# A change to a kernel

A Trainium2 kernel in raw Bass. Each change is traced through the code before it is run; then its result is given, and at the end why.

## The inputs

From the reference program:

~~~python
kernel_name = 'mk_prb_d1_jaxref_r4_eb16c9'
_drawn_inputs = setup_inputs
def setup_inputs(seed: int=0):
    np.random.seed(seed)
    _w = jnp.asarray
    def _L0_attn_setup():
        import jax, jax.numpy as jnp
        import numpy as np
        D_MODEL = 256
        STATE_DIM = 64
        BATCH = 4
        SEQ_LEN = 1024
        key = jax.random.key(seed)
        k_u, k_B, k_C = jax.random.split(key, 3)
        u = jax.random.normal(k_u, (BATCH, SEQ_LEN, D_MODEL), dtype=jnp.float32)
        log_lambda = jnp.linspace(2.94, 4.6, STATE_DIM, dtype=jnp.float32)
        B_w = jax.random.normal(k_B, (STATE_DIM, D_MODEL), dtype=jnp.float32) / np.sqrt(D_MODEL)
        C_w = jax.random.normal(k_C, (D_MODEL, STATE_DIM), dtype=jnp.float32) / np.sqrt(STATE_DIM)
        D = jnp.ones((D_MODEL,), dtype=jnp.float32)
        return {'u': u, 'log_lambda': log_lambda, 'B_w': B_w, 'C_w': C_w, 'D': D}
    _L0_attn_in = _L0_attn_setup()
    def _L0_ffn_setup():
        import jax, jax.numpy as jnp
        import numpy as np
        B, S, D, E, F = (4, 512, 256, 8, 1024)
        MIN_CAPACITY = 4
        def _make_waff():
            g = D // E
            scale = E / D
            w = np.zeros((E, D), np.float32)
            for i in range(E):
                w[i, i * g:(i + 1) * g] = scale
            return jnp.asarray(w)
        key = jax.random.key(seed)
        ks = jax.random.split(key, 6)
        inputs = jax.random.normal(ks[0], (B, S, D), dtype=jnp.float32)
        W1 = jax.random.normal(ks[1], (E, D, F), dtype=jnp.float32) * (1.0 / np.sqrt(D))
        b1 = jnp.zeros((E, F), dtype=jnp.float32)
        W2 = jax.random.normal(ks[2], (E, F, D), dtype=jnp.float32) * (1.0 / np.sqrt(F))
        b2 = jnp.zeros((E, D), dtype=jnp.float32)
        return {'inputs': inputs, 'waff': _make_waff(), 'W1': W1, 'b1': b1, 'W2': W2, 'b2': b2, 'affinity_threshold': jnp.float32(0.5)}
    _L0_ffn_in = _L0_ffn_setup()
    _d = {'L0_attn_u': _L0_attn_in['u'], 'L0_attn_log_lambda': _L0_attn_in['log_lambda'], 'L0_attn_B_w': _L0_attn_in['B_w'], 'L0_attn_C_w': _L0_attn_in['C_w'], 'L0_attn_D': _L0_attn_in['D'], 'L0_ffn_waff': _L0_ffn_in['waff'], 'L0_ffn_W1': _L0_ffn_in['W1'], 'L0_ffn_b1': _L0_ffn_in['b1'], 'L0_ffn_W2': _L0_ffn_in['W2'], 'L0_ffn_b2': _L0_ffn_in['b2'], 'L0_ffn_affinity_threshold': _L0_ffn_in['affinity_threshold']}
    _x0 = _d['L0_attn_u']
    _d['L0_attn_u'] = jax.random.normal(jax.random.fold_in(jax.random.key(seed), 1), (16, 512, 256), dtype=_x0.dtype)
    del _x0
    return _d
def setup_inputs(seed=0):
    import zlib
    import numpy as np
    out = dict(_drawn_inputs(seed))
    spreads = {'L0_attn_D': (1.0, 0.2), 'L0_ffn_b1': (0.0, 0.302), 'L0_ffn_b2': (0.0, 0.1)}
    factors = {}
    for name, (base, spread) in spreads.items():
        noise = np.random.default_rng([zlib.crc32(name.encode()), seed]).standard_normal(out[name].shape)
        drawn = base * np.exp(spread * noise) if base else spread * noise
        out[name] = jnp.asarray(drawn.astype(out[name].dtype))
    for name, factor in factors.items():
        out[name] = (out[name] * factor).astype(out[name].dtype)
    return out
~~~

## The kernel

This version passes the check below. Parts that the changes do not touch are left out, as marked.

~~~python
import concourse.bass as bass
from concourse import mybir
from contextlib import ExitStack
F32 = mybir.dt.float32
F16 = mybir.dt.float16
I32 = mybir.dt.int32
ACT = mybir.ActivationFunctionType
ALU = mybir.AluOpType
AX = mybir.AxisListType
P = 128
def moe_ssm_kernel(nc, u, log_lambda, B_w, C_w, D_w, waff, W1, b1, W2, b2, threshold, out, xn_dram, base_dram, num_dram):
    B, S, D = u.shape
    N = B_w.shape[0]
    E, _, F = W1.shape
    Q = S // P
    T = B * Q
    TE = T * E
    TOKENS = B * S
    K = D // P
    C = F // P
    W = 2 * P
    NT = TOKENS // W + E - 1
    NS = 2 * NT
    PAIRS = B // 2
    UW = K * F
    NE = N + E
    QD = Q * D
# ... lines 28 to 31 left out
    UNITS = 2 * E
    LATE = 4
    EARLY = UNITS - LATE
# ... lines 35 to 42 left out
    with ExitStack() as ctx:
# ... lines 44 to 47 left out
        def part(t, off, n):
            return t[:, off:off + n]
        area = sb("area", 4 * E * UW // 2)
        ring = sb("ring", 4 * UW)
        work = sb("work", 10 * QD)
# ... lines 53 to 61 left out
        c_bc = sb("c_bc", D)
# ... lines 63 to 66 left out
        small = sb("small", 96)
# ... lines 68 to 71 left out
        tmp_i = sb("tmp_i", 2 * E, I32)
# ... lines 73 to 86 left out
        idx_x = sb("idx_x", 8, I32)
# ... lines 88 to 104 left out
        TG = T // 4
        PLANE = TG * NS // 2
        lo16 = [part(area, (UNITS - 4) * UW + n * TG * P // 2, TG * P // 2).bitcast(F16).rearrange("p (t l) -> p t l", l=P)
# ... lines 108 to 114 left out
        g_bc = part(work, 4 * QD, E * D)
        o = 4 * QD + E * D
        a_rows, eq_rows, key_hi, oh, aff, rden = [part(work, o + n * TE, TE) for n in range(6)]
        planes = [part(area, plane_at + n * PLANE, PLANE) for n in range(3)] + [part(work, o + 4 * TE, PLANE)]
        planes = [x.bitcast(F16).rearrange("p (t j) -> p t j", j=NS) for x in planes]
# ... lines 120 to 124 left out
        def twice(x):
            return x.bitcast(F16).rearrange("p (t two) -> p t two", two=2)
        hi16, low16, mtok16 = twice(hi_f), twice(lo_f), twice(mtok)
        kept_tok = rowmax
        o += 7 * T
        mask_slot = part(work, o, NS)
        idx_all = part(work, o + NS, NS).bitcast(I32)
        o += 2 * NS
        assert o <= 10 * QD
        scan_e, pos4, gap, pick = [part(work, n * TE, TE) for n in range(4)]
        pos_i, hi_i, lo_i = [part(work, 2 * TE + n * T, T).bitcast(I32) for n in range(3)]
        tcmp = part(work, 3 * TE, NT * E)
        key_i = part(work, 3 * TE, TE).bitcast(I32)
        stats = aff[:, 0:T * 6]
# ... lines 139 to 147 stand in the diff
        st_b = ring[0:N, o:o + D]
        st_c = ring[:, o + D:o + D + K * N].rearrange("p (k n) -> p k n", k=K)
        st_w = ring[0:E, o + 2 * D:o + 3 * D]
# ... lines 151 to 155 left out
        h32 = part(ring, 0, HW)
        hpar = [part(ring, HW, HW), part(ring, 2 * HW, HW)]
        hhi = [x[:, 0:HW // 2].bitcast(F16) for x in hpar]
        hlo = [x[:, HW // 2:HW].bitcast(F16) for x in hpar]
        yr = [part(ring, 3 * HW + n * 2 * D, 2 * D) for n in range(2)]
        og = [part(ring, 3 * HW + (2 + n) * 2 * D, 2 * D) for n in range(2)]
        bg = [part(work, n * 2 * D, 2 * D) for n in range(2)]
# ... lines 163 to 171 left out
        ps_num = psum("ps_num", TE)
        ps_g = psum("ps_g", TE)
# ... lines 174 to 178 left out
        ps_x = [ps_num, ps_g]
        ps_o = ps_bu
        s = {n: sem(n) for n in (
            "p_early", "p_late", "consts", "pe_const", "dve_const", "act_const", "lam_exp",
            "x_in0", "x_in1", "x_in2", "x_in3", "x_in4", "x_in5", "x_in6", "x_in7", "x_in8",
            "w_in0", "w_in1", "w_in2", "w_in3", "w_late0", "w_late1",
            "ve_ok", "std", "rstd_ok", "xn_ok", "xt_ok", "xt_out", "bu_ok", "scan_ok", "num_ok", "y_ok", "dx_ok", "base_ok",
            "xn_out0", "xn_out1", "xn_out2", "xn_out3", "xn_out4", "xn_out5", "xn_out6", "xn_out7",
# ... lines 187 to 193 stand in the diff
            "f_xt", "f_xhi", "f_xlo", "f_h", "f_gelu", "f_hhi", "f_hlo", "f_y", "f_yr", "f_ym", "f_o")}
        def zero_out(i):
            return [ps_t[:, S:S + 2 * D], ps_g[:, 0:2 * D], ps_bu0[:, 0:2 * D], ps_bu1[:, 0:2 * D]][i]
# ... lines 197 to 200 left out
        def wait(eng, sm, v):
            if not (isinstance(v, int) and v <= 0):
                eng.wait_ge(sm, v)
# ... lines 204 to 207 left out
        SUMS = (1, 2, 3, 4, 6, 7, 8, 9, 10, 11, 12, 14)
        HIGHS = (3, 4, 5, 6, 7, 8, 9, 11, 12, 13, 14, 15)
        def xn_free(eng, i):
            eng.wait_ge(xn_out[i], 16)
            eng.wait_ge(s["dx_ok"], 2 * (2 * i + 2))
            eng.wait_ge(s["xt_ok"], K * (2 * i + 2))
        def home_free(eng, n):
            if n >= EARLY:
                eng.wait_ge(s["kept_inv"], 1)
# ... lines 217 to 221 left out
        def _(sp):
            def u_in(i):
                sp.dma_start(xu_cols(i).rearrange("p (b c) -> p b c", b=2), u_v[:, 2 * i:2 * i + 2, :]).then_inc(s[f"x_in{i + 1}"], 16)
            def raw_in(n):
                e, w = unit(n)
                if n == 14:
                    sp.wait_ge(s["wsum_ok"], EARLY)
                    sp.wait_ge(s["wscale_ok"], EARLY)
                elif n == 15:
                    sp.wait_ge(base_out[7], 16)
                elif n >= 4:
                    sp.wait_ge(s["wlo_ok"], n - 3)
                    wait(sp, s["g_pe"], n - 4 - E + 1)
                if w == 0:
                    sp.dma_start(raw_at(n).rearrange("p (k f) -> p k f", k=K), w1_v[e]).then_inc(w_in[n % 4], 16)
                else:
                    sp.dma_start(raw_at(n).rearrange("p (c d) -> p c d", c=C), w2_v[e]).then_inc(w_in[n % 4], 16)
            def xn_store(i):
                sp.wait_ge(s["xn_ok"], 2 * i + 2)
                sp.dma_start(xn_v[:, 2 * i:2 * i + 2, :], xn_cols(i).rearrange("p (b c) -> p b c", b=2)).then_inc(xn_out[i], 16)
            def base_store(i):
                sp.wait_ge(s["base_ok"], 2 * i + 2)
                sp.dma_start(base_v[:, 2 * i:2 * i + 2, :], xu_cols(i).rearrange("p (b c) -> p b c", b=2)).then_inc(base_out[i], 16)
            for b in range(2):
                sp.dma_start(xu_(b), u_v[:, b, :]).then_inc(s[f"x_in{b}"], 16)
# ... lines 247 to 257 left out
            sp.wait_ge(s["pe_const"], 2)
            sp.wait_ge(s["consts"], 2)
            raw_in(3)
            sp.wait_ge(s["bmax_ok"], 1)
            sp.dma_start(bmax_rows.rearrange("a (p e) -> (a p) e", e=E), bmax[:, 0:E]).then_inc(s["bmax_out"], 16)
            xn_store(1)
            base_store(0)
            sp.wait_ge(s["bmax_out"], 16)
            sp.dma_start(b1_all, bmax_rows.rearrange("a c -> (a c)").partition_broadcast(P)).then_inc(s["bmax_in"], 16)
            xn_store(2)
            raw_in(4)
            base_store(1)
            raw_in(5)
            xn_store(3)
            raw_in(6)
            base_store(2)
            raw_in(7)
            xn_store(4)
            raw_in(8)
            base_store(3)
            raw_in(9)
            xn_store(5)
            raw_in(10)
            base_store(4)
            xn_store(6)
# ... lines 283 to 300 stand in the diff
            g = nc.gpsimd
            link_n = [0]
            def link(ins):
                link_n[0] += 1
                ins.then_inc(s["r_pool"], 1)
                pool.wait_ge(s["r_pool"], link_n[0])
# ... lines 307 to 323 left out
            def gate(before):
                wait(pool, s["gates"], before)
                g.tensor_tensor(cnt[:, 5:6], ones[:, 0:1], ones[:, 0:1], ALU.add).then_inc(s["gates"], 1)
            pool.wait_ge(s["p_late"], 4 * 16)
            for b in range(B):
                pool.wait_ge(s["xn_ok"], b + 1)
                wait(pool, s["dx_ok"], 2 * b)
                pieces = [slice(q * D, (q + 1) * D) for q in range(Q)]
                for x in pieces:
                    last = g.tensor_tensor(dxn[:, x], xn_(b)[:, x], d_bc[:], ALU.mult)
                last.then_inc(s["dx_ok"], 1)
                pool.wait_ge(s["dx_ok"], 2 * b + 1)
# ... lines 336 to 341 stand in the diff
            for p in range(2):
                g.memset(xg[p], 0.0).then_inc(s["cleared"], 1)
            pool.wait_ge(s["low_ok"], 1)
            pool.wait_ge(s["hi_found"], 1)
            g.tensor_scalar(search[:, 4:5], search[:, 0:1], -1.0, None, ALU.mult)
# ... lines 347 to 356 stand in the diff
            bound = pool.to_reg(TOKENS - 1)
            def is_tile(j):
                return not isinstance(j, int) or 0 <= j < NT
# ... lines 360 to 374 stand in the diff
                    gate(gate_no)
                    gate_no = gate_no + 1
                if is_tile(t_base):
                    g.tensor_copy(idx_b[:, 2 * rb:2 * rb + 2], idx_all[:, bass.ds(t_base * 2, 2)]).then_inc(s["ib"], 1)
                if is_tile(t_out):
                    for h in range(2):
                        g.indirect_dma_start(out=out_rows,
                                             out_offset=bass.IndirectOffsetOnAxis(
                                                 ap=idx_b[:, 2 * ro + h:2 * ro + h + 1], axis=0),
                                             in_=og[ro % 2][:, h * D:(h + 1) * D], in_offset=None,
                                             bounds_check=bound, oob_is_err=False).then_inc(sc[ro % 2], 16)
                if is_tile(t_base):
                    pool.wait_ge(s["ib"], t_base + 1)
                    gate(gate_no)
                    gate_no = gate_no + 1
                    for h in range(2):
                        g.indirect_dma_start(out=bg[rb % 2][:, h * D:(h + 1) * D], out_offset=None, in_=base_dram,
                                             in_offset=bass.IndirectOffsetOnAxis(
                                                 ap=idx_b[:, 2 * rb + h:2 * rb + h + 1], axis=0),
                                             bounds_check=bound, oob_is_err=False).then_inc(gb[rb % 2], 16)
                return gate_no
            def step(m, r, gate_no):
                if is_tile(m):
                    gate_no = rows_in(m, r, gate_no)
                return out_and_base(m - 5, m - 3, (r + 3) % 4, (r + 1) % 4, gate_no)
# ... lines 400 to 407 stand in the diff
                g.memset(bg[p], 0.0).then_inc(s["cleared"], 1)
            pool.wait_ge(s["cleared"], 4)
            gates = out_and_base(-2, 0, 2, 0, gates)
# ... lines 411 to 426 left out
        def _(act):
# ... lines 428 to 446 left out
                last.then_inc(s["xn_ok"], 1)
            def turned(b):
                for k in range(K):
# ... lines 450 to 467 stand in the diff
            normal(1)
            turned(0)
            act.wait_ge(s["p_early"], 4 * 16)
            a.activation(lam[0:N, 1:2], lam[0:N, 0:1], ACT.Exp, scale=-1.0).then_inc(s["lam_exp"], 1)
            for b in range(B):
                if b % 2 == 0 and b // 2 + 1 < PAIRS:
                    deviation(b // 2 + 1)
                if b + 1 < B:
                    turned(b + 1)
                if b + 2 < B:
                    normal(b + 2)
                if b == 1:
                    act.wait_ge(s["b1_ok"], 1)
                    a.activation(small[:, 0:E], ps_g[:, 0:E], ACT.Sqrt).then_inc(s["act_const"], 1)
                    a.activation(gelu_b[:, :], b1t[:, :], ACT.Gelu).then_inc(s["gelu_ok"], 1)
                if b == 13:
                    act.wait_ge(s["xnorm_ok"], 1)
                    a.activation(sq0, xnorm, ACT.Sqrt).then_inc(s["xroot_ok"], 1)
# ... lines 486 to 492 stand in the diff
            act.wait_ge(s["rows_t"], 1)
            a.copy(a_rows, ps_t[:, 0:S]).then_inc(s["rows_ok"], 1)
# ... lines 495 to 500 stand in the diff
                chain[0] += 1
                ins.then_inc(s["search"], 1)
# ... lines 503 to 513 left out
            def second_half(n):
                if n == 4:
                    split_x(0, 0)
# ... lines 517 to 523 stand in the diff
                    zero_rows(3)
                if n == 7:
                    step(1, 1)
                if n == 10:
                    step(2, 0)
            def split_x(j, p):
                act.wait_ge(s["f_xt"], j + 1)
                if not (isinstance(j, int) and j < 2):
# ... lines 532 to 534 left out
            def hidden(j, between=None):
                e = act.value_load(tile_expert[0:1, bass.ds(j, 1)], min_val=0, max_val=E - 1)
                for qt in range(4):
                    act.wait_ge(s["f_h"], j * 4 + (1 + qt))
                    if not (isinstance(j, int) and j < 1):
                        act.wait_ge(s["f_hlo"], (j - 1) * 4 + (1 + qt))
                    for c in range(qt * CQ, (qt + 1) * CQ):
                        ins = a.activation(h32[:, c * W:(c + 1) * W], ps_h[qt][:, c % CQ * W:(c % CQ + 1) * W], ACT.Gelu,
                                           bias=b1t[:, bass.ds(e * C + c, 1)], scale=inv_in[:, bass.ds(e, 1)])
                    ins.then_inc(s["f_gelu"], 1)
                    if qt == 1 and between:
                        between()
# ... lines 547 to 553 stand in the diff
                    split_x(j + 1, 1 - p)
                    hidden(j)
                if isinstance(j, int) and 4 <= j < 4 + LATE:
                    n = EARLY + j - 4
                    act.wait_ge(s[f"w_late{n % 2}"], 16 * ((n - EARLY) // 2 + 1))
                    high_part(n, late_at(n))
            act.wait_ge(s["key_hi_ok"], 1)
            find(key_hi, 14, s["hi_found"], None)
            act.wait_ge(s["key_lo_ok"], 1)
            find(key_hi, 16, s["lo_found"], second_half)
# ... lines 564 to 570 left out
        def _(pe):
            t = nc.tensor
            pe.wait_ge(s["consts"], 1)
            def turn(b):
                pe.wait_ge(s["xn_ok"], b + 1)
                for k in range(K):
                    wait(pe, s["xt_out"], K * (b - 1) + k + 1)
# ... lines 578 to 590 left out
            def states_in(b):
                pe.wait_ge(s["xt_out"], K * (b + 1))
                wait(pe, s["scan_ok"], b - 1)
# ... lines 594 to 602 left out
            def states_out(b):
                pe.wait_ge(s["scan_ok"], b + 1)
                wait(pe, s["base_ok"], b)
# ... lines 606 to 616 left out
            def bound(n, dst):
                return t.matmul(dst, wsum[:, n:n + 1].to_broadcast([P, P]), ident[:], start=True, stop=True)
            pe.wait_ge(s["dve_const"], 1)
            for b in range(B):
# ... lines 621 to 629 left out
                if b - 1 in SUMS:
                    n = SUMS.index(b - 1)
                    pe.wait_ge(s["wsum_ok"], n + 1)
                    pe.wait_ge(s["dve_const"], 2)
                    wait(pe, s["wscale_ok"], n)
                    bound(n, ps_g[:, 0:P]).then_inc(s["bound_ok"], 1)
            def zero_row(e):
                n = E + e
                pe.wait_ge(w_in[n % 4], 16 * (n // 4 + 1))
                pe.wait_ge(s["gelu_ok"], 1)
                if e == 2:
                    pe.wait_ge(s["wscale_ok"], EARLY)
                if e == 4:
                    pe.wait_ge(s["counts_used"], 1)
# ... lines 644 to 647 left out
                last.then_inc(s["g_pe"], 1)
# ... lines 649 to 651 left out
            pe.wait_ge(s["aff_ok"], 1)
            pe.wait_ge(s["xt_out"], K * B)
            for q in range(Q):
                last = t.transpose(every_q(ps_t[:, 0:S], q), aff[:, q * P:(q + 1) * P], ident[:])
            last.then_inc(s["rows_t"], 1)
            pe.wait_ge(s["affsum_ok"], 1)
            t.matmul(ps_num[:, AFF_AT:AFF_AT + 1], ones[:], small[:, 16:17], start=True, stop=True).then_inc(s["aff_t"], 1)
            states_out(B - 2)
            zero_row(2)
            def tokens_of(g):
                pe.wait_ge(s["places_ok"], g + 1)
                pe.wait_ge(s["exp_ok"], 1)
# ... lines 664 to 667 left out
            pe.wait_ge(s["oh_ok"], 1)
            pe.wait_ge(s["consts"], 2)
            pe.wait_ge(s["scan_ok"], B)
            t.matmul(ps_bu0[:, 0:E], tri16[:], rc16[:], start=True, stop=True)
            t.matmul(ps_bu1[:, 0:E], ones16[:], rc16[:], start=True, stop=True).then_inc(s["counts_ok"], 1)
            states_out(B - 1)
# ... lines 674 to 681 left out
            def kept_rows():
                pe.wait_ge(s["kept_ok"], 1)
                for q in range(Q):
                    last = t.transpose(ps_num[:, q * P:(q + 1) * P], every_q(eq_rows, q), ident[:])
                last.then_inc(s["kept_t"], 1)
            def late_bounds():
                pe.wait_ge(s["wsum_ok"], UNITS)
                for n in range(EARLY, UNITS):
                    last = bound(n, ps_num[:, (n - EARLY) * P:(n - EARLY + 1) * P])
                last.then_inc(s["bound_ok"], 1)
# ... lines 692 to 698 stand in the diff
                pe.wait_ge(gx[p], k * 32 + 32)
                if not (isinstance(j, int) and j < 2):
                    pe.wait_ge(s["f_xlo"], j - 1)
                for kk in range(K):
                    for h in range(2):
                        last = t.transpose(ps_x[p][:, kk * W + h * P:kk * W + (h + 1) * P],
                                           xg[p][:, h * D + kk * P:h * D + (kk + 1) * P], ident[:])
                last.then_inc(s["f_xt"], 1)
            def up_weights(j):
                e = pe.value_load(tile_expert[0:1, bass.ds(j, 1)], min_val=0, max_val=E - 1)
                return pe.snap(e * (2 * UW))
            def up(j, p, w0, between=None):
                pe.wait_ge(s["f_xlo"], j + 1)
                for qt in range(4):
                    if not (isinstance(j, int) and j < 1):
# ... lines 714 to 725 left out
            def down(j, p):
# ... lines 727 to 730 left out
                if isinstance(j, int) and j < E:
                    pe.wait_ge(s["wlo_ok"], E + j + 1)
                if isinstance(j, int) and j < 2:
                    pe.wait_ge(s["g_out"], 3 + j)
                for h in range(2):
                    for c in range(C):
                        if h == 0 and c % CQ == 0:
                            pe.wait_ge(s["f_hlo"], j * 4 + (1 + c // CQ))
                        wh = area16[:, bass.ds(w0 + c * D, D)]
                        wl = area16[:, bass.ds(w0 + (UW + c * D), D)]
# ... lines 741 to 746 left out
                last.then_inc(s["f_y"], 1)
            pe.wait_ge(s["idx_ok"], 1)
            pe.wait_ge(s["tiles_ok"], 1)
# ... lines 750 to 756 stand in the diff
                    pe.wait_ge(s["base_ok"], B)
                    pe.wait_ge(s["g_out"], 1)
                    def second_rows():
                        pe.wait_ge(s["g_out"], 2)
                        rows_t(1, 1, 0)
# ... lines 762 to 779 stand in the diff
            for j in range(PEEL):
                step(j, j % 2, j // 2)
            with pe.Fori(PEEL // 2, NT // 2) as i:
# ... lines 783 to 788 left out
        def _(dve):
            v = nc.vector
            link_n = [0]
            def link(ins):
                link_n[0] += 1
                ins.then_inc(s["dve_chain"], 1)
                dve.wait_ge(s["dve_chain"], link_n[0])
# ... lines 796 to 824 left out
            def states(b):
                dve.wait_ge(s["bu_ok"], b + 1)
                wait(dve, s["y_ok"], b - 1)
                v.tensor_tensor_scan(hs[b % 2][0:NE, :], lam_c[0:NE, :].to_broadcast([NE, S]), ps_bu[b % 2][0:NE, :], 0.0,
                                     ALU.mult, ALU.add).then_inc(s["scan_ok"], 1)
            def add_y(b):
                dve.wait_ge(s["y_ok"], b + 1)
                dve.wait_ge(s["dx_ok"], 2 * b + 2)
                v.tensor_tensor(xu_(b), ps_y[:, :], xu_(b), ALU.add).then_inc(s["base_ok"], 1)
            def scale_from(n, count, sums):
                m, ex = wmax[:, n:n + count], exps[:, n:n + count]
                link(v.tensor_reduce(m, sums.rearrange("p (n c) -> p n c", c=P), AX.X, ALU.max))
                link(v.tensor_scalar(ex, m.bitcast(I32), 23, None, ALU.logical_shift_right))
                link(v.tensor_scalar(ex, ex, -1.0, 268.0, ALU.mult, ALU.add))
                link(v.tensor_scalar(ex, ex, 250.0, 4.0, ALU.min, ALU.max))
                v.tensor_scalar(scale_w[:, n:n + count].bitcast(I32), ex, 23, None,
                                ALU.logical_shift_left).then_inc(s["wscale_ok"], 1)
            def weight_scales(n):
                dve.wait_ge(s["bound_ok"], n + 1)
                scale_from(n, 1, ps_g[:, 0:P])
            def late_scales():
                dve.wait_ge(s["bound_ok"], EARLY + 1)
                scale_from(EARLY, LATE, ps_num[:, 0:LATE * P])
            def low_part(n, src):
                e, w = unit(n)
                dve.wait_ge(s["whi_ok"], n + 1)
# ... lines 851 to 857 stand in the diff
                v.tensor_reduce(wsum[:, n:n + 1], raw_at(n), AX.X, ALU.max, apply_absolute_value=True).then_inc(s["wsum_ok"], 1)
            def te(x):
                return x.rearrange("p (t e) -> p t e", e=E)
            def et(x):
                return x.rearrange("p (e t) -> p t e", e=E)
            def bt_(x):
                return x.rearrange("p (t a) -> p t a", a=1).to_broadcast([P, T, E])
            def be_(x):
                return x.rearrange("p (a e) -> p a e", a=1).to_broadcast([P, T, E])
# ... lines 867 to 882 left out
            def setup():
                dve.wait_ge(s["pe_const"], 2)
                v.tensor_copy(c_bc[:, :], ps_g[:, 128:128 + D])
                v.tensor_copy(b1t[:, :], ps_g[:, 384:384 + E * C]).then_inc(s["b1_ok"], 1)
# ... lines 887 to 889 left out
            def w_norms():
# ... lines 891 to 893 left out
                v.tensor_tensor(small[:, 32:40], small[:, 24:32], ps_g[:, 0:E], ALU.mult).then_inc(s["dve_const"], 1)
# ... lines 895 to 897 left out
            def square_norms():
                var = mv[:, :].rearrange("p (b q m) -> p b q m", q=Q, m=2)[:, :, :, 1]
                link(v.tensor_tensor(newt[:, :], rstd[:, :], rstd[:, :], ALU.mult))
                v.tensor_tensor(xnorm.rearrange("p (q b) -> p b q", q=Q), newt[:, :].rearrange("p (b q) -> p b q", q=Q), var,
                                ALU.mult).then_inc(s["xnorm_ok"], 1)
            def norms():
                dve.wait_ge(s["xroot_ok"], 1)
                dve.wait_ge(s["xnorm_ok"], 1)
# ... lines 906 to 915 left out
            order, first = small[:, 40:48], small[:, 81:85]
            for b in range(B):
# ... lines 918 to 934 left out
                if b - 1 in HIGHS and HIGHS.index(b - 1) < 10:
                    low_part(HIGHS.index(b - 1), raw_at(HIGHS.index(b - 1)))
# ... lines 937 to 940 left out
                if b == 8:
                    dve.wait_ge(s["bmax_in"], 16)
                    v.tensor_reduce(bmax[:, E:2 * E], b1_all.rearrange("a (p e) -> a e p", e=E), AX.X, ALU.max).then_inc(s["bmax_used"], 1)
                if b == 14:
                    norms()
                    denominators()
            dve.wait_ge(s["num_ok"], B)
            v.tensor_tensor(aff, ps_num[:, 0:TE], rden, ALU.mult).then_inc(s["aff_ok"], 1)
# ... lines 949 to 969 stand in the diff
            link(v.tensor_scalar(small[:, 18:19], cap, -2.0, float(S + 1), ALU.mult, ALU.add))
            link(v.scalar_tensor_tensor(out=kth, in0=small[:, 18:19], scalar=kneg, in1=cap, op0=ALU.mult, op1=ALU.add))
            v.tensor_scalar(search[:, 3:4], kth, -2.0, float(S + 1), ALU.mult, ALU.add)
# ... lines 973 to 975 left out
            v.tensor_copy(key_hi, key_i).then_inc(s["key_hi_ok"], 1)
            link(v.tensor_tensor(et(oh), be_(order), bt_(best), ALU.is_equal))
            link(v.tensor_tensor_scan(scan_e, ones[:, 0:1].to_broadcast([P, TE]), oh, 0.0, ALU.mult, ALU.add))
            so_far = scan_e.rearrange("p (e t) -> p e t", e=E)[:, :, T - 1]
            v.tensor_copy(rc16[:], so_far).then_inc(s["oh_ok"], 1)
            add_y(B - 2)
# ... lines 982 to 984 left out
            dve.wait_ge(s["counts_ok"], 1)
# ... lines 986 to 996 left out
            v.scalar_tensor_tensor(out=adj, in0=adj, scalar=float(W), in1=n_e, op0=ALU.mult, op1=ALU.add).then_inc(s["counts_used"], 1)
            dve.wait_ge(s["counts_used"], 1)
# ... lines 999 to 1015 left out
            def places(g):
# ... lines 1017 to 1021 left out
                if g == 3:
                    dve.wait_ge(s["rows_t"], 1)
                    dve.wait_ge(s["affsum_ok"], 1)
# ... lines 1025 to 1044 left out
            v.tensor_copy(idx_all, iv).then_inc(s["idx_ok"], 1)
# ... lines 1046 to 1051 left out
            v.tensor_copy(tile_expert[:, :], te_f).then_inc(s["tiles_ok"], 1)
            def kept():
                dve.wait_ge(s["lo_found"], 1)
                thr = small[:, 26:27]
                thr = small[:, 57:58]
                link(v.tensor_copy(bits[:, 0:1], search[:, 4:5]))
                link(v.tensor_scalar(search[:, 5:6], search[:, 0:1], -1.0, None, ALU.mult))
                link(v.tensor_copy(bits[:, 1:2], search[:, 5:6]))
                link(v.tensor_scalar(bits[:, 2:3], bits[:, 0:1], 16, None, ALU.logical_shift_left))
                link(v.tensor_tensor(bits[:, 3:4], bits[:, 2:3], bits[:, 1:2], ALU.bitwise_or))
                link(v.tensor_tensor(thr, bits[:, 3:4].bitcast(F32), sign, ALU.mult))
                gt, run = gap, pick
                link(v.tensor_scalar(gt, a_rows, thr, 0.0, ALU.is_gt, ALU.add, accum_out=cnt[:, 3:4]))
                link(v.tensor_tensor(small[:, 58:59], cap, cnt[:, 3:4], ALU.subtract))
                link(v.tensor_scalar(eq_rows, a_rows, thr, None, ALU.is_equal))
                link(v.tensor_tensor_scan(run, ones[:, 0:1].to_broadcast([P, S]), eq_rows, 0.0, ALU.mult, ALU.add))
                link(v.scalar_tensor_tensor(out=eq_rows, in0=run, scalar=small[:, 58:59], in1=eq_rows,
                                            op0=ALU.is_le, op1=ALU.mult))
                v.tensor_tensor(eq_rows, eq_rows, gt, ALU.add).then_inc(s["kept_ok"], 1)
            def kept_places():
                dve.wait_ge(s["kept_t"], 1)
                v.tensor_tensor(te(gap), te(ps_num[:, 0:S]), et(oh), ALU.mult).then_inc(s["kept_read"], 1)
                dve.wait_ge(s["kept_read"], 1)
                link(v.tensor_reduce(kept_tok.rearrange("p (b q) -> p q b", q=Q), gap.rearrange("p (q b e) -> p q b e", q=Q, e=E),
                                     AX.X, ALU.add))
                link(v.tensor_copy(mtok16, both(kept_tok)))
                dve.wait_ge(s["plane_used"], 4)
                for i in range(4):
                    last = v.tensor_tensor(pairs(planes[i]), pairs(planes[i]), of(mtok16[:, i * TG:(i + 1) * TG, :], NS), ALU.mult)
                last.then_inc(s["slots_ok"], 1)
# ... lines 1082 to 1088 stand in the diff
                link(v.tensor_scalar(tmp_i[:, 0:E], tmp_i[:, 0:E], 1.0, None, ALU.max))
                v.tensor_scalar(inv_in[:, :].bitcast(I32), tmp_i[:, 0:E], 23, None, ALU.logical_shift_left).then_inc(s["scales_ok"], 1)
                dve.wait_ge(s["scales_ok"], 1)
                link(v.scalar_tensor_tensor(out=small[:, 48:56], in0=inv_in[:, :], scalar=float(D) * 2.0 ** 15 * XS,
                                            in1=bmax[:, E:2 * E], op0=ALU.mult, op1=ALU.add))
                power_of_two(h_scale[:, :], small[:, 48:56], E, exp_h[:, :])
            def out_scales(e0, e1, scaled):
                dve.wait_ge(s["wscale_ok"], scaled)
                t_ = tmp_i[:, e0:e1]
                link(v.scalar_tensor_tensor(out=t_, in0=exps[:, E + e0:E + e1], scalar=-1.0, in1=exp_h[:, e0:e1],
                                            op0=ALU.mult, op1=ALU.subtract))
# ... lines 1100 to 1104 left out
            def x_low(j, p):
                dve.wait_ge(s["f_xhi"], j + 1)
                v.scalar_tensor_tensor(out=xlo[p].rearrange("p k t -> p (k t)"), in0=ps_x[p][:, 0:K * W], scalar=XS,
                                       in1=xhi[p].rearrange("p k t -> p (k t)"), op0=ALU.mult,
                                       op1=ALU.subtract).then_inc(s["f_xlo"], 1)
            def h_parts(j, p):
                e = dve.value_load(tile_expert[0:1, bass.ds(j, 1)], min_val=0, max_val=E - 1)
                for qt in range(4):
                    cs = slice(qt * QW, (qt + 1) * QW)
                    dve.wait_ge(s["f_gelu"], j * 4 + (1 + qt))
                    if qt == 0 and not (isinstance(j, int) and j < 2):
                        dve.wait_ge(s["f_y"], j - 1)
                    v.tensor_scalar(hhi[p][:, cs], h32[:, cs], h_scale[:, bass.ds(e, 1)], None,
                                    ALU.mult).then_inc(s["f_hhi"], 1)
                    dve.wait_ge(s["f_hhi"], j * 4 + (1 + qt))
                    v.scalar_tensor_tensor(out=hlo[p][:, cs], in0=h32[:, cs], scalar=h_scale[:, bass.ds(e, 1)],
                                           in1=hhi[p][:, cs], op0=ALU.mult, op1=ALU.subtract).then_inc(s["f_hlo"], 1)
            halves = [slice(h * D, (h + 1) * D) for h in range(2)]
            def drained(j, p):
                e = dve.value_load(tile_expert[0:1, bass.ds(j, 1)], min_val=0, max_val=E - 1)
                dve.wait_ge(s["f_y"], j + 1)
                for hs_ in halves:
                    last = v.scalar_tensor_tensor(out=yr[p][:, hs_], in0=ps_o[p][:, hs_], scalar=inv_out[:, bass.ds(e, 1)],
                                                  in1=g_bc[:, bass.ds(e * D, D)], op0=ALU.mult, op1=ALU.subtract)
                last.then_inc(s["f_yr"], 1)
            def result(j, p, k):
                dve.wait_ge(s["f_yr"], j + 1)
                dve.wait_ge(gb[p], k * 32 + 32)
                for h, hs_ in enumerate(halves):
                    last = v.scalar_tensor_tensor(out=yr[p][:, hs_], in0=yr[p][:, hs_],
                                                  scalar=mask_slot[:, bass.ds(j * 2 + h, 1)], in1=bg[p][:, hs_],
# ... lines 1136 to 1138 left out
                if not (isinstance(k, int) and k == 0):
                    dve.wait_ge(sc[p], k * 32)
                v.tensor_tensor(og[p].rearrange("p (h d) -> p h d", h=2), yr[p].rearrange("p (h d) -> p h d", h=2),
                                c_bc[:, :].rearrange("p (a d) -> p a d", a=1).to_broadcast([P, 2, D]),
                                ALU.add).then_inc(s["f_o"], 1)
            def step(j, p, k):
                x_low(j + 1, 1 - p)
                h_parts(j, p)
                if isinstance(j, int) and j < 4 + LATE:
# ... lines 1148 to 1164 stand in the diff
            link(v.memset(inv_out[:, E // 2:E], 1.0))
            out_scales(0, E // 2, EARLY)
            drained(0, 0)
            x_low(3, 1)
# ... lines 1169 to 1196 stand in the diff
            with dve.Fori(PEEL // 2, NT // 2) as i:
                for p in range(2):
                    step(i * 2 + p, p, i)
            h_parts(NT - 1, 0)
            drained(NT - 2, 1)
            result(NT - 2, 1, NT // 2 - 1)
            drained(NT - 1, 0)
# ... lines 1204 to 1227 left out
~~~

## The check

Each version is built for the chip and then run in the instruction-level simulator with its race detector on. The run must end, and the outputs must be finite and agree with the reference within bounds. A version can fail by a data race, a semaphore race, a deadlock, NaN or inf, wrong values, a read of memory that it has not written, or a refusal by the build. The simulator fills memory that was never written with NaN and refuses most reads of bytes that still belong to an earlier tile. The race detector takes semaphore waits and drains, with what follows from them, as order. Queue order serves between TensorE's matmuls and transposes, except in the row-tile case below; on another engine it does not order a compute instruction's write after an earlier compute instruction's read, whatever the distance. It also counts as data races, when nothing orders them, two engines on one PSUM bank and 32-partition quadrant, reads included; two matmuls from different row tiles of one tiling mode into one bank and quadrant; and two Pool instructions in which different Q7 cores both read or both write the same 16 partitions, the cores being counted from each operand's start partition. A wait on an engine's compute instruction covers its earlier compute instructions. Most reads of SBUF or PSUM bytes last written under another tensor's name are refused, padding included.

## Change 1, to the kernel above

~~~diff
--- before.py
+++ after.py
@@ -139,9 +139,10 @@
         mv, ve, nmr, newt = a_rows[:, 0:2 * T], a_rows[:, 2 * T:3 * T], a_rows[:, 3 * T:4 * T], a_rows[:, 4 * T:5 * T]
         junk = g_bc[:, 0:UW // 2].bitcast(F16)
         b1_all = g_bc[:, UW // 2:UW // 2 + E * P]
+        junk_late = part(work, 3 * QD, UW // 2).bitcast(F16)
         raw_late = part(work, 4 * QD + E * D, UW)
         def late_at(n):
-            return part(area, (UNITS - 1) * UW, UW) if n == EARLY + 1 else raw_late
+            return part(area, (UNITS - 1) * UW, UW) if n % 2 == 0 else raw_late
         def raw_at(n):
             return {14: g_bc, 15: part(area, (UNITS - 1) * UW, UW)}.get(n, raw[n % 4])
         o = 3 * UW
@@ -187,7 +188,7 @@
             "base_out0", "base_out1", "base_out2", "base_out3", "base_out4", "base_out5", "base_out6", "base_out7",
             "wsum_ok", "bound_ok", "wscale_ok", "whi_ok", "wlo_ok", "g_pe", "g_out", "c_ok", "b1_ok",
             "low_ok", "dve_chain", "r_pool", "bmax_ok", "bmax_out", "bmax_in", "bmax_used", "scales_ok",
-            "xnorm_ok", "xroot_ok", "gelu_ok", "aff_ok", "affsum_ok", "rows_t", "aff_t", "rows_ok", "oh_ok", "counts_ok", "exp_ok", "counts_used", "tiles_ok",
+            "xnorm_ok", "xroot_ok", "gelu_ok", "aff_ok", "affsum_ok", "rows_t", "aff_t", "rows_ok", "oh_ok", "counts_ok", "exp_ok", "counts_used", "tiles_ok", "sig_ok", "cap_ok",
             "search", "key_hi_ok", "hi_found", "key_lo_ok", "lo_found", "places_ok", "plane_used", "idx_ok",
             "kept_ok", "kept_t", "kept_read", "slots_ok", "kept_inv", "mask_ok",
             "gx0", "gx1", "gb0", "gb1", "sc0", "sc1", "ix", "ib", "gates", "cleared",
@@ -283,18 +284,19 @@
             raw_in(11)
             base_store(5)
             xn_store(7)
+            raw_in(12)
             base_store(6)
-            raw_in(12)
             raw_in(13)
             raw_in(14)
             base_store(7)
             raw_in(15)
-            sp.wait_ge(s["slots_ok"], 1)
+            sp.wait_ge(s["g_pe"], E)
+            sp.wait_ge(s["wsum_ok"], UNITS)
             for n in range(EARLY, UNITS):
                 if n == EARLY + 1:
-                    sp.wait_ge(s["kept_inv"], 1)
+                    sp.wait_ge(s["slots_ok"], 1)
                 if n > EARLY + 1:
-                    sp.wait_ge(s["wlo_ok"], n - 1 if n == EARLY + 2 else n)
+                    sp.wait_ge(s["wlo_ok"], n - 1)
                 sp.dma_start(late_at(n).rearrange("p (c d) -> p c d", c=C), w2_v[unit(n)[0]]).then_inc(s[f"w_late{n % 2}"], 16)
         @block.gpsimd
         def _(pool):
@@ -336,6 +338,14 @@
                 for x in pieces:
                     last = g.tensor_tensor(xu_(b)[:, x], xu_(b)[:, x], dxn[:, x], ALU.add)
                 last.then_inc(s["dx_ok"], 1)
+            pool.wait_ge(s["sig_ok"], 1)
+            cap, whole, over = small[:, 21:22], small[:, 17:18], small[:, 18:19]
+            link(g.tensor_scalar(cap, small[:, 18:19], float(S), None, ALU.mult))
+            link(g.tensor_copy(tmp_i[:, 0:1], cap))
+            link(g.tensor_copy(whole, tmp_i[:, 0:1]))
+            link(g.tensor_scalar(over, whole, cap, None, ALU.is_gt))
+            link(g.tensor_tensor(cap, whole, over, ALU.subtract))
+            g.tensor_scalar(cap, cap, 4.0, float(S), ALU.max, ALU.min).then_inc(s["cap_ok"], 1)
             for i in range(8):
                 pool.wait_ge(xn_out[i], 16)
             pool.wait_ge(s["y_ok"], B)
@@ -347,10 +357,6 @@
             link(g.tensor_scalar(key_hi, key_hi, search[:, 0:1], 2.0 ** 17, ALU.add, ALU.mult))
             g.memset(search[:, 0:1], -(2.0 ** 15 - 0.5))
             g.tensor_tensor(key_hi, key_hi, low_half, ALU.add).then_inc(s["key_lo_ok"], 1)
-            def add_zero_row(e):
-                pool.wait_ge(s["g_out"], e // 2 + 1)
-                wait(pool, s["c_ok"], e)
-                g.tensor_tensor(c_bc[:, :], c_bc[:, :], g_bc[:, e * D:(e + 1) * D], ALU.add).then_inc(s["c_ok"], 1)
             gx, gb, sc = [s["gx0"], s["gx1"]], [s["gb0"], s["gb1"]], [s["sc0"], s["sc1"]]
             pool.wait_ge(s["cleared"], 2)
             pool.wait_ge(s["idx_ok"], 1)
@@ -360,15 +366,18 @@
             def rows_in(m, r, gate_no):
                 wait(pool, s["f_xt"], m - 1)
                 gate(gate_no)
-                g.tensor_copy(idx_x[:, 2 * r:2 * r + 2], idx_all[:, bass.ds(m * 2, 2)]).then_inc(s["ix"], 1)
-                pool.wait_ge(s["ix"], m + 1)
-                gate(gate_no + 1)
+                direct = isinstance(m, int) and m < 4
+                if not direct:
+                    g.tensor_copy(idx_x[:, 2 * r:2 * r + 2], idx_all[:, bass.ds(m * 2, 2)]).then_inc(s["ix"], 1)
+                    pool.wait_ge(s["ix"], m - 3)
+                    gate(gate_no + 1)
                 for h in range(2):
                     g.indirect_dma_start(out=xg[r % 2][:, h * D:(h + 1) * D], out_offset=None, in_=xn_dram,
                                          in_offset=bass.IndirectOffsetOnAxis(
-                                             ap=idx_x[:, 2 * r + h:2 * r + h + 1], axis=0),
+                                             ap=idx_all[:, 2 * m + h:2 * m + h + 1] if direct else
+                                             idx_x[:, 2 * r + h:2 * r + h + 1], axis=0),
                                          bounds_check=bound, oob_is_err=False).then_inc(gx[r % 2], 16)
-                return gate_no + 2
+                return gate_no + (1 if direct else 2)
             def out_and_base(t_out, t_base, ro, rb, gate_no):
                 if is_tile(t_out):
                     pool.wait_ge(s["f_o"], t_out + 1)
@@ -400,8 +409,6 @@
             gates = 0
             for m in range(4):
                 gates = rows_in(m, m, gates)
-            for e in range(E):
-                add_zero_row(e)
             for n in range(8):
                 pool.wait_ge(base_out[n], 16)
             for p in range(2):
@@ -450,18 +457,20 @@
                     act.wait_ge(s["xt_ok"], K * b + k + 1)
                     wait(act, s["bu_ok"], b - 1)
                     a.copy(xnt[b % 2][:, k, :], ps_t[:, k * S:(k + 1) * S]).then_inc(s["xt_out"], 1)
-            def weight_sum(n):
+            def weight_sum(n, junk):
                 act.wait_ge(w_in[n % 4], 16 * (n // 4 + 1))
                 wait(act, s["wsum_ok"], n)
                 a.activation(junk, raw_at(n), ACT.Abs, accum_out=wsum[:, n:n + 1]).then_inc(s["wsum_ok"], 1)
             def high_part(n, src):
                 e, w = unit(n)
                 act.wait_ge(s["wscale_ok"], min(n, EARLY) + 1)
+                if n == UNITS - 1:
+                    act.wait_ge(s["wlo_ok"], n)
                 home_free(act, n)
                 a.activation(high(e, w, 0, UW), src, ACT.Copy, scale=scale_w[:, n:n + 1]).then_inc(s["whi_ok"], 1)
             def zero_rows(i):
                 act.wait_ge(s["g_pe"], (7, 7, 7, 8)[i])
-                act.wait_ge(s["wsum_ok"], EARLY + 1)
+                act.wait_ge(s["wsum_ok"], EARLY + 2)
                 a.copy(g_bc[:, 2 * i * D:(2 * i + 2) * D], zero_out(i)).then_inc(s["g_out"], 1)
             deviation(0)
             normal(0)
@@ -486,7 +495,7 @@
                 if b in HIGHS:
                     high_part(HIGHS.index(b), raw_at(HIGHS.index(b)))
                 if b in SUMS:
-                    weight_sum(SUMS.index(b))
+                    weight_sum(SUMS.index(b), junk)
             a.activation(small[:, 62:63], lam_c, ACT.Exp)
             act.wait_ge(s["aff_ok"], 1)
             a.activation(signs, aff, ACT.Copy, accum_out=small[:, 16:17]).then_inc(s["affsum_ok"], 1)
@@ -495,6 +504,8 @@
             act.wait_ge(s["aff_t"], 1)
             a.activation(small[:, 20:21], ps_num[:, AFF_AT:AFF_AT + 1], ACT.Exp, scale=-1.0 / (TOKENS * E), bias=thr_bc[:, :]).then_inc(s["exp_ok"], 1)
             a.activation(small[:, 62:63], lam_c, ACT.Gelu)
+            act.wait_ge(s["dx_ok"], 2 * B)
+            weight_sum(EARLY, junk_late)
             bias, total, above, shift = [search[:, n:n + 1] for n in range(4)]
             chain = [0]
             def then(ins):
@@ -517,7 +528,6 @@
                     zero_rows(0)
                     zero_rows(1)
                 if n == 5:
-                    act.wait_ge(s["wsum_ok"], EARLY + 2)
                     act.wait_ge(s["scales_ok"], 1)
                     step(0, 0)
                     zero_rows(2)
@@ -547,7 +557,7 @@
             def step(j, p):
                 if isinstance(j, int) and j == 0:
                     hidden(0, lambda: split_x(1, 1))
-                elif isinstance(j, int) and j in (3, 4):
+                elif isinstance(j, int) and j in (4, 5):
                     hidden(j)
                     split_x(j + 1, 1 - p)
                 else:
@@ -692,7 +702,7 @@
             def kept_slots():
                 pe.wait_ge(s["slots_ok"], 1)
                 for i in range(T):
-                    last = t.matmul(ps_g[:, 0:NS], lo16[i // TG][:, i % TG, :], planes[i // TG][:, i % TG, :], start=(i == 0), stop=(i == T - 1))
+                    last = t.matmul(ps_num[:, 0:NS], lo16[i // TG][:, i % TG, :], planes[i // TG][:, i % TG, :], start=(i == 0), stop=(i == T - 1))
                 last.then_inc(s["kept_inv"], 1)
             gx = [s["gx0"], s["gx1"]]
             def rows_t(j, p, k):
@@ -750,7 +760,7 @@
             pe.wait_ge(s["wlo_ok"], E)
             def step(j, p, k):
                 first = j if isinstance(j, int) else PEEL
-                if first not in (0, 3, 4):
+                if first not in (0, 4, 5):
                     rows_t(j + 1, 1 - p, k + p)
                 if first == 0:
                     pe.wait_ge(s["rows_ok"], 1)
@@ -762,18 +772,18 @@
                     up(0, 0, first_weights, second_rows)
                 else:
                     up(j, p, up_weights(j))
-                if first == 3:
+                if first == 4:
+                    rows_t(5, 1, 2)
                     kept_rows()
-                if first == 4:
+                if first == 5:
                     pe.wait_ge(s["mask_ok"], 1)
-                    rows_t(5, 1, 2)
+                    rows_t(6, 0, 3)
                 if first > 0:
                     down(j - 1, 1 - p)
                 if first == 2:
                     late_bounds()
-                if first == 3:
+                if first == 4:
                     pe.wait_ge(s["kept_read"], 1)
-                    rows_t(4, 0, 2)
                     kept_slots()
             first_weights = up_weights(0)
             rows_t(0, 0, 0)
@@ -851,7 +861,7 @@
                 home_free(dve, n)
                 v.scalar_tensor_tensor(out=low(e, w, 0, UW), in0=src, scalar=scale_w[:, n:n + 1], in1=high(e, w, 0, UW),
                                        op0=ALU.mult, op1=ALU.subtract).then_inc(s["wlo_ok"], 1)
-            late_order = (14, 12, 13, 15)
+            late_order = (12, 14, 13, 15)
             def largest(n):
                 dve.wait_ge(w_in[n % 4], 16 * (n // 4 + 1))
                 dve.wait_ge(s["wsum_ok"], EARLY + list(late_order).index(n))
@@ -949,21 +959,16 @@
             dve.wait_ge(s["aff_ok"], 1)
             link(v.tensor_reduce(rowmax, te(aff), AX.X, ALU.max))
             link(v.tensor_tensor(te(gap), te(aff), bt_(rowmax), ALU.subtract))
+            dve.wait_ge(s["exp_ok"], 1)
+            link(v.tensor_scalar(small[:, 17:18], small[:, 20:21], 1.0, None, ALU.add))
+            v.reciprocal(small[:, 18:19], small[:, 17:18]).then_inc(s["sig_ok"], 1)
             link(v.scalar_tensor_tensor(out=te(pick), in0=te(gap), scalar=NEAR, in1=be_(order),
                                         op0=ALU.is_ge, op1=ALU.mult))
             link(v.tensor_reduce(best, te(pick), AX.X, ALU.max))
             dve.wait_ge(s["rows_ok"], 1)
             cap = small[:, 21:22]
             link(v.tensor_scalar(eq_rows, a_rows, 0.0, 0.0, ALU.is_ge, ALU.add, accum_out=cnt[:, 2:3]))
-            dve.wait_ge(s["exp_ok"], 1)
-            link(v.tensor_scalar(small[:, 17:18], small[:, 20:21], 1.0, None, ALU.add))
-            link(v.reciprocal(small[:, 18:19], small[:, 17:18]))
-            link(v.tensor_scalar(cap, small[:, 18:19], float(S), None, ALU.mult))
-            link(v.tensor_copy(tmp_i[:, 0:1], cap))
-            link(v.tensor_copy(small[:, 17:18], tmp_i[:, 0:1]))
-            link(v.tensor_tensor(small[:, 18:19], small[:, 17:18], cap, ALU.is_gt))
-            link(v.tensor_tensor(cap, small[:, 17:18], small[:, 18:19], ALU.subtract))
-            link(v.tensor_scalar(cap, cap, 4.0, float(S), ALU.max, ALU.min))
+            dve.wait_ge(s["cap_ok"], 1)
             sign, kth, kneg = small[:, 22:23], small[:, 23:24], small[:, 17:18]
             link(v.tensor_tensor(kneg, cnt[:, 2:3], cap, ALU.is_lt))
             link(v.tensor_scalar(sign, kneg, -2.0, 1.0, ALU.mult, ALU.add))
@@ -1082,7 +1087,7 @@
             def kept_mask():
                 dve.wait_ge(s["kept_inv"], 1)
                 dve.wait_ge(s["idx_ok"], 1)
-                v.tensor_scalar(mask_slot, ps_g[:, 0:NS], 0.5, None, ALU.is_ge).then_inc(s["mask_ok"], 1)
+                v.tensor_scalar(mask_slot, ps_num[:, 0:NS], 0.5, None, ALU.is_ge).then_inc(s["mask_ok"], 1)
             def tile_scales():
                 ex_in = exps[:, 0:E]
                 link(v.tensor_scalar(tmp_i[:, 0:E], ex_in, -1.0, 254.0 - 11.0, ALU.mult, ALU.add))
@@ -1148,17 +1153,20 @@
                     low_part(EARLY + j - 4, late_at(EARLY + j - 4))
                 drained(j - 1, 1 - p)
                 result(j - 1, 1 - p, k - 1 + p)
+            def zero_sum():
+                dve.wait_ge(s["g_out"], PAIRS // 2)
+                link(v.tensor_reduce(key_hi[:, 0:D], g_bc.rearrange("p (e d) -> p d e", e=E), AX.X, ALU.add))
+                v.tensor_tensor(c_bc[:, :], c_bc[:, :], key_hi[:, 0:D], ALU.add).then_inc(s["c_ok"], 1)
             tile_scales()
             largest(14)
             x_low(0, 0)
-            largest(12)
             largest(13)
             x_low(1, 1)
             dve.wait_ge(s["wsum_ok"], EARLY + 3)
             h_parts(0, 0)
+            x_low(2, 0)
             low_part(10, raw[2])
             low_part(11, raw[3])
-            x_low(2, 0)
             dve.wait_ge(s["wlo_ok"], EARLY)
             h_parts(1, 1)
             largest(15)
@@ -1169,28 +1177,29 @@
             h_parts(2, 0)
             drained(1, 1)
             late_scales()
+            x_low(4, 0)
             kept()
+            zero_sum()
+            h_parts(3, 1)
             dve.wait_ge(s["f_yr"], 2)
             out_scales(E // 2, E, EARLY + 1)
             kept_places()
-            x_low(4, 0)
-            h_parts(3, 1)
+            x_low(5, 1)
+            h_parts(4, 0)
             kept_mask()
             dve.wait_ge(s["mask_ok"], 1)
-            dve.wait_ge(s["c_ok"], E)
+            dve.wait_ge(s["c_ok"], 1)
             result(0, 0, 0)
+            drained(2, 0)
             result(1, 1, 0)
-            drained(2, 0)
-            x_low(5, 1)
-            h_parts(4, 0)
-            low_part(EARLY, raw_late)
+            drained(3, 1)
+            low_part(EARLY, late_at(EARLY))
             result(2, 0, 1)
-            drained(3, 1)
             x_low(6, 0)
             h_parts(5, 1)
-            low_part(EARLY + 1, late_at(EARLY + 1))
             result(3, 1, 1)
             drained(4, 0)
+            low_part(EARLY + 1, late_at(EARLY + 1))
             result(4, 0, 2)
             for j in range(6, PEEL):
                 step(j, j % 2, j // 2)
~~~

### Trace

1. Hunks in order.
 - Names: adds `junk_late` (work cols 3*QD..4*QD). `late_at` now goes by parity: 12 and 14 in area slot 15, 13 and 15 in `raw_late`.
 - Semaphores `sig_ok`, `cap_ok` are added.
 - SP: `raw_in(12)` goes ahead of `base_store(6)`; late loads get new waits.
 - Pool: `cap` is computed here; `add_zero_row` goes; rows_in reads `idx_all` directly for m<4.
 - ACT: `weight_sum(n, junk)`, a sum of unit 12 into `junk_late`, an extra wait for `high_part(15)`, `zero_rows` on EARLY + 2, split order for tiles 4 and 5.
 - PE: `kept_slots` writes `ps_num`; `rows_t` skip set becomes (0, 4, 5); kept work moves from step 3 to step 4.
 - DVE: `late_order`, cap removed, `kept_mask` on `ps_num`, `zero_sum`, reordered tile schedule.

2. Numbers. B=16, S=512, D=256, so Q=4, T=64, TE=512, QD=1024, UW=2048, UNITS=16, EARLY=12. NT = 32+7 = 39, NS = 78.

3. Sum order. ACT makes `wsum_ok` 12, then `weight_sum(EARLY, junk_late)` waits 12 and makes 13. `largest(14)` waits EARLY+1 = 13 and makes 14; 13 waits 14; 15 waits 15. `zero_rows` overwrites `g_bc`, which holds raw 14, after 14 = EARLY + 2. Each increment waits for the former, so the two engines do not race on the semaphore.

4. Late buffers. Load 12 goes into slot 15, where raw 15 lay; SP waits `g_pe` 8 (zero_row(7) read it) and `wsum_ok` 16. Load 14 reuses slot 15 after `wlo_ok` 13, which is low_part(12). Load 15 reuses `raw_late` after 14. If unit 15's home is slot 15, `high_part(15)` would cover late 14; `act.wait_ge(s["wlo_ok"], n)` with n = 15 means low_part(14) has ended. `raw_late` is cols 6*QD..8*QD, i.e. `a_rows`, `eq_rows`, `key_hi`, `oh`; load 13 waits `slots_ok`, set by the last DVE op of kept_places, after `zero_sum` in DVE order. Closed.

5. `junk_late` covers 3*QD..4*QD. `act.wait_ge(s["dx_ok"], 2 * B)` orders the Pool users. Whether an xn store also reads there rests on left-out layout lines; nothing is concluded.

6. cap on Pool. `sig_ok` follows the reciprocal; each Pool op before the last is linked; DVE waits `cap_ok` before it writes `kneg` into small[:, 17:18]. All operands are SBUF, so Pool may touch them. In rows_in, m = 4 makes `ix` 1 and waits m-3 = 1: consistent.

7. `zero_sum`: waits `g_out` >= PAIRS//2 = 4, all four `zero_rows`. It writes `key_hi` after kept(), which waited `lo_found`, so ACT has finished reading it. `c_ok` reaches 1 and is awaited as 1.

8. PSUM `ps_num` is `ps_x[0]`. In PE program order its writers in steps 1 to 5 are now:
 - step 1: `rows_t(2, 0, 1)`;
 - step 2: `late_bounds()`, at `ps_num[:, (n - EARLY) * P:...]`, cols 0..511;
 - step 3: `rows_t(4, 0, 2)`, since 3 left the skip set (j=3, k=1, p=1);
 - step 4: `kept_rows`, `kept_slots`;
 - step 5: `rows_t(6, 0, 3)` after `mask_ok`.
 The later part closes: up(4) waits `f_xlo` 5 before kept_rows, kept_slots waits `kept_read`, and rows_t(6) waits `mask_ok`.

9. Question: does anything keep rows_t(4) behind the reader of the bounds? The reader is DVE `late_scales`: `dve.wait_ge(s["bound_ok"], EARLY + 1)`, then `scale_from(EARLY, LATE, ps_num[:, 0:LATE * P])`, a tensor_reduce over those 512 columns.
 After late_bounds, the last thing in step 2, PE goes to step 3, whose first act is rows_t(4). It waits `gx[0]` >= 2*32+32 = 96 and `f_xlo` >= j-1 = 3, then transposes into `ps_x[0]` at kk*256 + h*128, all of 0..511.
 `f_xlo` 3 is x_low(2, 0), which DVE now runs after h_parts(0, 0), well before largest(15) and late_scales.

10. Could `gx0` carry the order? The fifth gather is rows_in(4), which waits `f_xt` 3 (rows_t(2) on PE), two gates and `ix`. Ahead of it Pool waits for base stores, `cleared` and base gathers; none printed waits for `wscale_ok` 13 or later DVE work. Pool lines 411 to 426 are left out, but step, rows_in and out_and_base are printed, and with m = 4 the out tile is -1, so no `f_o` wait arises.
 Could `down(1)` or `up(2)` carry it? Both precede late_bounds on PE, whereas late_scales follows late_bounds, so their waits cannot cover it. `up(3)` comes after rows_t(4).

11. How did the old order close it? Step 3 skipped the early rows_t(4); kept_rows waited `kept_ok`, raised after late_scales on DVE, and rows_t(4) came after `kept_read`. That wait is gone from ahead of rows_t(4). `x_low(4, 0)` after `late_scales()` on DVE orders only DVE's own reading of tile 4, not PE's write.

12. So PE's write to `ps_num` and DVE's read of the same columns have no order. The PSUM page of the Trainium skill says that TensorE writing and VectorE reading one bank and quadrant at once is a collision, with wrong data for the reader; it asks for semaphore guards by bank and quadrant. ACT `split_x(4, 0)` also reads that bank, ordered after rows_t(4) only, so it is unordered with the reduce too.

13. Deadlock check. x_low(2) before low_part(10) needs split_x(2), fed by rows_t(2) at the start of PE step 1, before down(0). x_low(4) before kept() needs ACT step 3, which follows find's end and `lo_found`. kept() does not need h_parts(3). In step 4, rows_t(5) and kept_rows need only `f_xlo` 4 and `kept_ok`; down(3) needs h_parts(3), which DVE reaches after zero_sum. kept_mask follows kept_slots. raw_in(12) needs `g_pe` 1 and `wlo_ok` 9, neither dependent on base_store(6). No cycle appears.

14. Weighing: only step 9 yields a fault, and it is missing order in the printed program on every schedule. If the gather came late the values could still be right, but the detector goes by order. The forecast is a data race on `ps_num` between rows_t(4) on PE and late_scales on DVE.

Verdict before the run: it fails with a data race (chance of passing: 4 in 100).

### Result

The version failed with a data race.

~~~text
PsumBankConflict: PSUM bank conflict (core 0): DVE READ(ps_num) and the earlier PE WRITE(ps_num) both use PSUM bank 6, partitions 0-31, and nothing orders them: the earlier instruction is PE instruction #709 and engine DVE is only synchronized with PE instructions through #705.
Prior Instruction I-4138 :  PE Matmult out=[dt.float32@ps_num_set+384:[[512, 128], [1, 128]]] in=[dt.float32@ident_set:[[128, 128], [1, 128]], dt.float32@work_set+2432:[[10240, 128], [1, 128]]] start_tensor_calc=True stop_tensor_calc=True is_transpose=True tile_size=(128, 128) tile_position=(0, 0)  update:S[f_xt]++1
Current Instruction I-9504 : DVE TensorReduce wait:S[bound_ok]>=13 out=[dt.float32@wmax_set+12:[[16, 128], [1, 4]]] in=[dt.float32@ps_num_set:[[512, 128], [128, 4], [1, 128]]] op=AluOpType.max axis=AxisListType.X  update:S[dve_chain]++1
~~~

## Trying a fix

Steps 8 to 12 found this fault. PE instruction #709 is a transpose of rows_t(4), here at ps_num column 384; DVE I-9504 is the reduce in late_scales, waiting for bound_ok 13. The repair puts wscale_ok 13, raised after that reduce, ahead of rows_t(4).

~~~diff
--- before.py
+++ after.py
@@ -761,4 +761,6 @@
             def step(j, p, k):
                 first = j if isinstance(j, int) else PEEL
+                if first == 3:
+                    pe.wait_ge(s["wscale_ok"], EARLY + 1)
                 if first not in (0, 4, 5):
                     rows_t(j + 1, 1 - p, k + p)
~~~

wscale_ok reaches 13 only in late_scales, behind the linked reduce, so the wait orders the whole read before rows_t(4). No cycle arises: late_scales needs up(2), down(1) and late_bounds, all in PE step 2 or earlier. The later ps_num uses are ordered by f_xlo 5, kept_read and mask_ok. The remaining risk is a hidden fault, likely around junk_late or the loop's gate counts, which rest on left-out lines. Chance of passing: 79 in 100.

The patched version failed with a data race.

~~~text
RaceCondition: Single-core race (core 0)
WRITE(ring) without proper synchronization with prior op READ(ring) which is DVE instruction #471, but this WRITE is only synchronized with DVE instructions through #470.
Prior Instruction I-9638 : DVE TensorTensor wait:S[f_ym]>=1 out=[dt.float32@ring_set+7168:[[8192, 128], [1, 512]]] in=[dt.float32@ring_set+6144:[[8192, 128], [1, 512]], dt.float32@c_bc_set:[[256, 128], [0, 2], [1, 256]]] op=AluOpType.add  update:S[f_o]++1
[cut]
~~~

### A second try, on top of the first

The first fault is gone; another that it hid now shows. The one printed instruction, DVE #471 (I-9638, f_ym 1), is the last add of result(0, 0, 0): it reads yr[0], ring columns 6144 to 6655. The message is cut before the write; the printed order gives drained(2, 0), which writes yr[0] next and waits for f_y, covering DVE only through #470. The change moved it ahead of result(1, 1, 0), whose own f_ym wait covered the add. The same slip stands at drained(3, 1), now straight behind result(1, 1, 0) on yr[1]. Queue order does not cover a write after a read on DVE. Each add raises f_o, so waits for 1 and 2 supply the order and keep the new sequence. drained(4, 0) already has covering DVE waits in h_parts(5, 1).

~~~diff
--- before.py
+++ after.py
@@ -1193,6 +1193,8 @@
             dve.wait_ge(s["c_ok"], 1)
             result(0, 0, 0)
+            dve.wait_ge(s["f_o"], 1)
             drained(2, 0)
             result(1, 1, 0)
+            dve.wait_ge(s["f_o"], 2)
             drained(3, 1)
             low_part(EARLY, late_at(EARLY))
~~~

f_o is raised once per tile by the add that reads yr, so counts 1 and 2 order both reads before the rewrites. Both producers are earlier on the same queue, so no deadlock is added, and no tile or buffer changes place. Later drains of yr have h_parts or f_ym waits between. What remains is a fault in the later tiles or the loop, likely in left-out lines if anywhere. Chance of passing: 83 in 100.

The patched version passed the check.

The runs confirm that the PSUM conflict and the `ring` race are gone; the patched version was not run on a chip. "waits for f_y, covering DVE only through #470" misplaces the cover: by the printed waits `f_y` 3 reaches no further than `late_scales`, through the first try's wait for `wscale_ok` 13; #470 is likely covered by the add's `f_ym` wait. Both faults are cured. `rows_t(4)` and `up(3)` give up their overlap with `late_scales`.

## Why change 1 failed

The deciding rule is that a TensorE write and a VectorE read of one PSUM bank and quadrant need a wait between them; the message and the PSUM page give it. Before the change, `rows_t(4)` came after `kept_read`, which DVE raises after `late_scales`. The second rule is the check's: DVE queue order does not order a write after an earlier read.

The first fault could harm a chip too: accesses at the same time collide, and a transpose landing first replaces the bounds. For the rewrite of `yr` only the check's rule is shown; no run shows that a chip would go wrong there, so the two `f_o` waits may do no more than meet the check.

The trace in hindsight. The forecast was right, for the right cause. Step 9 decided it, with step 11 showing what had protected the passing kernel.
Step 10, "Pool waits for base stores, `cleared` and base gathers": the printed Pool code issues base gathers but waits on `ib` and `gates`, with no `gb` wait.
Step 13, "need only `f_xlo` 4 and `kept_ok`": `rows_t(5)` also waits for `gx1` 2*32+32 = 96.
Neither alters the finding.
Step 14, "only step 9 yields a fault", missed a second one, on `yr`. The first run stopped at the PSUM conflict and did not show it; the first try's run did, for `yr[0]`. The same order on `yr[1]` was mended with it and shown by no run.
Step 10 rests partly on left-out Pool lines. The result settles its doubt: no hidden wait ordered the pair. Step 12's second pair, `split_x(4, 0)` against the reduce, rests on left-out `split_x` lines and was not run by itself; in the patched version `rows_t(4)` follows the reduce, and `split_x(4, 0)` follows `rows_t(4)`.

To carry over. When a PE write into a shared PSUM bank is moved ahead of waits it used to follow, list every other engine's pending read or write of that bank and quadrant, and find the waits that order each against the PE write, with a read of the old values first. A later read on the reading engine does not hold back the PE write. When two calls on one engine swap places, check also which waits inside them ordered a rewrite after an earlier read.
